# A change to a kernel

A Trainium2 kernel in raw Bass. Each change is traced through the code before it is run; then its result is given, and at the end why.

## The inputs

The reference program's inputs, by name, type and shape:

~~~text
x: float32 [128, 64, 256]
cond_256: float32 [128, 64]
L0_cond_weight: float32 [256]
L0_cond_bias: float32 [256]
L0_cond_lin_w: float32 [256, 64]
L0_cond_lin_b: float32 [256]
L1_cond_attn_gamma_w: float32 [256, 64]
L1_cond_attn_beta_w: float32 [256, 64]
L1_cond_W_q: float32 [256, 256]
L1_cond_W_k: float32 [256, 256]
L1_cond_W_v: float32 [256, 256]
L1_cond_W_o: float32 [256, 256]
L1_cond_attn_alpha_w: float32 [256, 64]
L1_cond_ffn_gamma_w: float32 [256, 64]
L1_cond_ffn_beta_w: float32 [256, 64]
L1_cond_gate_w: float32 [1024, 256]
L1_cond_hidden_w: float32 [1024, 256]
L1_cond_out_w: float32 [256, 1024]
L1_cond_out_b: float32 [256]
L1_cond_ffn_alpha_w: float32 [256, 64]
~~~

## The kernel

This version passes the check below. Parts that the changes do not touch are left out, as marked.

~~~python
from contextlib import ExitStack
import concourse.bass as bass
from concourse import mybir
ALU = mybir.AluOpType
ACT = mybir.ActivationFunctionType
F32 = mybir.dt.float32
F32R = mybir.dt.float32r
AX_X = mybir.AxisListType.X
P = 128
BATCH, SEQ, D = 128, 64, 256
HEADS, DH, HID, COND = 16, 16, 1024, 64
TOKENS = BATCH * SEQ
KT = D // P
HT = HID // P
BLK = 512
TILES = BLK // P
NBLK = TOKENS // BLK
PART = BLK // 2
PSEQ = PART // SEQ
NPART = 2 * NBLK
HALF = P // 2
NC = 4
VW = 2 * DH
SCALE = (HEADS / D) ** 0.5
ROOT_D = D ** -0.5
LN_EPS, RMS_EPS = 1e-5, 1e-6
SHIFT, A_GAMMA, A_BETA, A_ALPHA, F_GAMMA, F_BETA, F_ALPHA = range(7)
WQ, WK, WV, WO = range(4)
LN_W, LN_B, LIN_B, OUT_B = range(4)
RES = 5
FFN_AT = 12
FIRST_SLOT = -8
FFN_STEPS = 4 * NPART
LAST_SLOT = FFN_AT + FFN_STEPS + 2
SPLITS = {-4: (0, 2), -3: (4,), -2: (6,), 1: (5,), 3: (7,), 6: (8,), 9: (1,), 11: (3,), 12: (9,), 13: (10,), 14: (11,)}
SPLIT_ORDER = [c for chunks in SPLITS.values() for c in chunks]
OUT_W_AT = -3
QUAD = 32
def conditioned_block(nc, x, cond_t, mod_w, feat_vecs, attn_w, gate_w, hidden_w, out_w, identity, head_mask, out_t):
    with ExitStack() as ctx:
        def sb(name, shape, dt=F32):
            return ctx.enter_context(nc.sbuf_tensor(name, shape, dt))
        def sem(name):
            return ctx.enter_context(nc.semaphore(name))
        psum = ctx.enter_context(nc.psum_tensor("psum", [P, 8, BLK], F32))
        bank = [psum[:, i] for i in range(8)]
        gate_bank, hidden_bank, y_bank = bank[0], bank[1], bank[2]
        norm_bank, work = bank[1], bank[7]
        turn_bank = [work, gate_bank]
        score_bank = bank[3:7]
        scores = [psum[:, 3:7, 2 * i * P:(2 * i + 1) * P].rearrange("p r (a k) -> p r a k", k=SEQ) for i in range(2)]
        attended_t = psum[:, 3:7, P:2 * P].rearrange("p s (h t) -> p h s t", h=2)
        mod = sb("mod", [P, 7, KT, BATCH])
        vecs = sb("vecs", [P, 4, KT])
        w_sq = sb("w_sq", [P, KT])
        ident = sb("ident", [P, P])
        warm = sb("warm", [P, 2])
        minus_half = sb("minus_half", [P, TILES])
# ... lines 59 to 77 left out
        xn_hi = sb("xn_hi", [P, KT, PART], F32R)
        xn_lo = sb("xn_lo", [P, KT, PART], F32R)
        q_heads = sb("q_heads", [P, 2, KT, PSEQ, SEQ])
        w_raw = sb("w_raw", [P, 4 * KT * D])
        k_heads = sb("k_heads", [P, 2, KT, PSEQ, 2 * SEQ])
        v_diag = sb("v_diag", [P, 2, PSEQ, 2 * NC, VW])
        least = [sb(f"least{i}", [P, 8]) for i in range(2)]
        row_sum = [sb(f"row_sum{i}", [P, 8]) for i in range(2)]
        inv_sum = [sb(f"inv_sum{i}", [P, 8]) for i in range(2)]
        probs = [sb(f"probs{i}", [P, 8 * SEQ]) for i in range(2)]
        probsT = [sb(f"probsT{i}", [P, NC * P]) for i in range(2)]
        att_hi = sb("att_hi", [P, 2, PART], F32R)
        att_lo = sb("att_lo", [P, 2, PART], F32R)
        gated_a = sb("gated_a", [P, KT, PART])
        squares_f = sb("squares_f", [P, KT, PART])
        square_sum_f = sb("square_sum_f", [P, PART])
        normed_f = sb("normed_f", [P, KT, PART])
        xf_hi = [sb(f"xf_hi{i}", [P, KT, PART], F32R) for i in range(2)]
        xf_lo = [sb(f"xf_lo{i}", [P, KT, PART], F32R) for i in range(2)]
# ... lines 97 to 103 left out
        mod_stage = k_heads[0:COND].rearrange("p a b c d -> p (a b c d)")
        cond_sb = probs[0]
        loaded, mod_loaded, attn_loaded = sem("loaded"), sem("mod_loaded"), sem("attn_loaded")
        half_loaded, rest_loaded = sem("half_loaded"), sem("rest_loaded")
# ... lines 108 to 115 left out
        x_normed, x_turned, res_made = sem("x_normed"), sem("x_turned"), sem("res_made")
# ... lines 117 to 119 left out
        gamma_a, scaled_a, xn_a = sem("gamma_a"), sem("scaled_a"), sem("xn_a")
        hi_a, lo_a = sem("hi_a"), sem("lo_a")
        k_mm, k_out, q_mm, q_out, v_mm, v_out = (sem("k_mm"), sem("k_out"), sem("q_mm"), sem("q_out"),
                                                 sem("v_mm"), sem("v_out"))
        scored, least_made = sem("scored"), sem("least_made")
        scores_read, exp_made = sem("scores_read"), sem("exp_made")
        sum_made, inv_sum_made, probs_made = sem("sum_made"), sem("inv_sum_made"), sem("probs_made")
        probs_turned, probsT_out, attended = sem("probs_turned"), sem("probsT_out"), sem("attended")
        att_hi_made, att_lo_made, wo_mm = sem("att_hi_made"), sem("att_lo_made"), sem("wo_mm")
        gated_a_made, resid_made = sem("gated_a_made"), sem("resid_made")
# ... lines 130 to 135 left out
        block = ctx.enter_context(nc.Block())
        def is_part(m):
            return 0 <= m < NPART
        def is_seq(g):
            return 0 <= g < BATCH
        def is_step(f):
            return 0 <= f < FFN_STEPS
        def wide(g):
            return g < FFN_AT
        def is_group(grp):
            return is_part(grp + 2) or is_part(grp - 2)
        def norm_step(s):
            return 3 if s in (-2, -1) else s % PSEQ
        def split_no(c):
            return SPLIT_ORDER.index(c) + 1
        def norm_cols(grp, n):
            return slice(0 if is_part(grp + 2) else 2 * n, 4 * n if is_part(grp - 2) else 2 * n)
        def part_mod(row, m):
            return mod[:, row, :, m * PSEQ:(m + 1) * PSEQ].unsqueeze(3).broadcast_to([P, KT, PSEQ, SEQ])
        def kt_mod(row, kt, m):
            return mod[:, row, kt, m * PSEQ:(m + 1) * PSEQ].unsqueeze(2).broadcast_to([P, PSEQ, SEQ])
        def by_seq(ap):
            return ap.rearrange("p (s t) -> p s t", t=SEQ)
        def kt_by_seq(ap):
            return ap.rearrange("p k (s t) -> p k s t", t=SEQ)
        def res_part(m):
            return x_res[:, m // 2 % RES, :, m % 2 * PART:(m % 2 + 1) * PART]
        def proj_bank(w, m):
            return y_bank if m == 0 and w in (WQ, WV) else work
        def by_kt(ap):
            return ap.rearrange("p (k c) -> p k c", k=KT)
        def mod_bank(i, width):
            return bank[(0, 2, 3, 4)[i // 4]][:, i % 4 * P:i % 4 * P + width]
        def split_cols(w, i):
            return w[:, i].rearrange("p k d -> p (k d)")
        def raw_weight(i):
            return w_raw[:, i * KT * D:(i + 1) * KT * D]
        def ffn_cols(w, c):
            return w[:].rearrange("p w c -> p (w c)")[:, c * BLK:(c + 1) * BLK]
        def raw_cols(c):
            return ffn_raw[c // 4][:, c % 4 * BLK:(c % 4 + 1) * BLK]
        @block.sync
        def _(sp):
            def load_x(b):
                sp.dma_start(xin[b % 2][:], x[b * BLK:(b + 1) * BLK, :].rearrange("(t p) d -> p t d", p=P)
                             ).then_inc(x_loaded[b % 2], 16)
            def load_half(i):
                sp.dma_start(xin[0][:, 2 * i:2 * i + 2], x[i * PART:(i + 1) * PART, :].rearrange("(t p) d -> p t d", p=P)
                             ).then_inc(half_loaded if i == 0 else x_loaded[0], 16)
            def load_mod(first, last, signal):
                sp.dma_start(mod_stage[:, first * D:last * D].rearrange("p (w d) -> p w d", d=D),
                             mod_w[first:last].rearrange("w c d -> c w d")).then_inc(signal, 16)
            def store(m):
                sp.wait_ge(y_made, m + 1)
                sp.dma_start(out_t.rearrange("(k p) c -> p k c", p=P)[:, :, m * PART:(m + 1) * PART], res_part(m)
                             ).then_inc(stored[m // 2 % RES], 16)
# ... lines 192 to 223 left out
        def _(pe):
            def three_pass(out, stat_hi, stat_lo, mov_hi, mov_lo, first, last):
                pe.matmul(out, stat_hi, mov_hi, start=first, stop=False)
                pe.matmul(out, stat_hi, mov_lo, start=False, stop=False)
                return pe.matmul(out, stat_lo, mov_hi, start=False, stop=last)
            def modulation(first, rows):
                for i in range(first * KT, (first + rows) * KT):
                    row, kt = i // KT, i % KT
                    mm = pe.matmul(mod_bank(i, P), mod_stage[:, row * D + kt * P:row * D + (kt + 1) * P],
                                   cond_sb[0:COND, 0:BATCH], start=True, stop=True)
                mm.then_inc(mod_mm, 1)
            def norm_bank_read(j, grp):
                if j == 0 and is_part(grp + 2):
                    pe.wait_ge(res_made, 2 * (grp + 2) + 2)
                if j == 1 and is_group(grp):
                    pe.wait_ge(ms_read, grp + 3)
                if j == 2 and is_part(grp + 2):
                    pe.wait_ge(scaled_a, grp + 3)
                if j == 2 and is_part(grp - 2):
                    pe.wait_ge(scaled_f, grp - 1)
            def norm_bank_free(s):
                norm_bank_read(norm_step(s - 1), (s - 1) // PSEQ)
                if s - FFN_AT >= 1:
                    pe.wait_ge(prod_made, min(s - FFN_AT, FFN_STEPS))
            def turn_x(m):
                pe.wait_ge(x_normed, m + 1)
                for i in range(2):
                    for kt in range(KT):
                        mm = pe.transpose(norm_bank[:, kt * PART + i * P:kt * PART + (i + 1) * P],
                                          xin[m // 2 % 2][:, m % 2 * 2 + i, kt * P:(kt + 1) * P], ident[:])
                mm.then_inc(x_turned, 1)
            def turn_squares(grp):
                if is_part(grp + 2):
                    pe.wait_ge(sq_sum_a, grp + 3)
                    for i in range(2):
                        mm = pe.transpose(norm_bank[:, i * P:(i + 1) * P], square_sum_a[:, i * P:(i + 1) * P], ident[:])
                if is_part(grp - 2):
                    pe.wait_ge(sq_sum_f, grp - 1)
                    for i in range(2):
                        mm = pe.transpose(norm_bank[:, (2 + i) * P:(3 + i) * P], square_sum_f[:, i * P:(i + 1) * P], ident[:])
                mm.then_inc(ms_mm, 1)
            def spread_inverses(grp):
                pe.wait_ge(inv_made, grp + 3)
                cols = norm_cols(grp, 1)
                for i in range(cols.start, cols.stop):
                    mm = pe.transpose(norm_bank[:, i * P:(i + 1) * P], mean_sq[:, i:i + 1].broadcast_to([P, P]),
                                      ident[:])
                mm.then_inc(inv_spread, 1)
            def project(w, m):
                out = proj_bank(w, m)
                for mt in range(KT):
                    for kt in range(KT):
                        mm = three_pass(out[:, mt * PART:(mt + 1) * PART], w_hi[:, w, kt, mt * P:(mt + 1) * P],
                                        w_lo[:, w, kt, mt * P:(mt + 1) * P], xn_hi[:, kt], xn_lo[:, kt],
                                        kt == 0, kt == KT - 1)
                return mm
            def keys(m):
                if m == 0:
                    pe.wait_ge(w_lo_made, 4)
                pe.wait_ge(lo_a, m + 1)
                if m >= 3:
                    pe.wait_ge(gated_a_made, m - 2)
                elif m == 2:
                    pe.wait_ge(v_out, m)
                elif m == 1:
                    pe.wait_ge(k_out, m)
                project(WK, m).then_inc(k_mm, 1)
            def queries(m):
                if m >= 1:
                    pe.wait_ge(k_out, m + 1)
                project(WQ, m).then_inc(q_mm, 1)
            def values(m):
                pe.wait_ge(q_out, m + 1)
                for t in range(2):
                    tok = slice(t * P, (t + 1) * P)
                    for kt in range(KT):
                        mm = three_pass(proj_bank(WV, m)[:, t * D:(t + 1) * D], xn_hi[:, kt, tok], xn_lo[:, kt, tok],
                                        w_hi[:, WV, kt], w_lo[:, WV, kt], kt == 0, kt == KT - 1)
                mm.then_inc(v_mm, 1)
            def attention_out(m):
                pe.wait_ge(att_lo_made, m + 1)
                pe.wait_ge(v_out, min(m + 3, NPART))
                if m + 3 > NPART:
                    pe.wait_ge(gated_a_made, m)
                for mt in range(KT):
                    for hh in range(2):
                        mm = three_pass(work[:, mt * PART:(mt + 1) * PART], w_hi[:, WO, hh, mt * P:(mt + 1) * P],
                                        w_lo[:, WO, hh, mt * P:(mt + 1) * P], att_hi[:, hh], att_lo[:, hh],
                                        hh == 0, hh == 1)
                mm.then_inc(wo_mm, 1)
            def score_banks_free(s):
                if is_seq(s - 1):
                    pe.wait_ge(scores_read, s)
                if s % PSEQ == 0 and is_part(s // PSEQ - 2):
                    pe.wait_ge(att_lo_made, s // PSEQ - 1)
            def score(g):
# ... lines 320 to 324 left out
                for kt in range(KT):
                    for r in range(4):
                        rows = slice(r * QUAD, (r + 1) * QUAD)
                        mm = pe.matmul(score_bank[r][kt * SEQ:(kt + 1) * SEQ, g % 2 * 2 * P:(g % 2 * 2 + 1) * P], q_heads[rows, m % 2, kt, j],
                                       k_heads[rows, m % 2, kt, j], start=True, stop=True)
                mm.then_inc(scored, 1)
            def turn_bank_free(g):
                grp = (g + 2) // PSEQ
                if g % 2 == 1:
                    if g + 1 - FFN_AT >= 1:
                        pe.wait_ge(act_made, g + 1 - FFN_AT)
                elif g == 0:
                    pe.wait_ge(k_out, 2)
                elif g == 2:
                    pe.wait_ge(v_out, 2)
                elif g % PSEQ == 2:
                    pe.wait_ge(gated_a_made, grp - 1)
                elif is_part(grp + 1):
                    pe.wait_ge(q_out, grp + 2)
                if g >= 2:
                    pe.wait_ge(probsT_out, g - 1)
            def turn_probs(g):
                pe.wait_ge(probs_made, g + 1)
                turn_bank_free(g)
                for r in range(4):
                    mm = pe.transpose(turn_bank[g % 2][:, r * P:(r + 1) * P], probs[g % 2][:, r * P:(r + 1) * P],
                                      ident[:])
                mm.then_inc(probs_turned, 1)
            def turn_copied(s):
                if s % 2 == 0 and is_seq(s - 2):
                    pe.wait_ge(probsT_out, s - 1)
            def times_values(g):
                m, j = g // PSEQ, g % PSEQ
                if j == 0:
                    pe.wait_ge(v_out, m + 1)
                pe.wait_ge(probsT_out, g + 1)
                for hh in range(2):
                    for c in range(NC):
                        at = (2 * hh + c % 2) * P + c // 2 * SEQ
                        mm = pe.matmul(score_bank[j][c * VW:(c + 1) * VW, (2 + hh) * SEQ:(3 + hh) * SEQ],
                                       v_diag[:, m % 2, j, 2 * c + hh], probsT[g % 2][:, at:at + SEQ],
                                       start=True, stop=True)
                mm.then_inc(attended, 1)
            def up(out, which, t, m):
                for kt in range(KT):
                    cols = slice(kt * HID + t * P, kt * HID + (t + 1) * P)
                    mm = three_pass(out, ffn_hi[:, which, cols], ffn_lo[:, which, cols], xf_hi[m % 2][:, kt],
                                    xf_lo[m % 2][:, kt], kt == 0, kt == KT - 1)
                return mm
            def gate(f):
                m, q = f // PSEQ, f % PSEQ
# ... lines 376 to 383 left out
                if f % 2 == 0 and is_seq(f + FFN_AT - 1):
                    pe.wait_ge(probsT_out, f + FFN_AT)
                for u in range(2):
                    mm = up(gate_bank[:, u * PART:(u + 1) * PART], 0, 2 * q + u, m)
                mm.then_inc(gate_mm, 1)
            def hidden(f):
                m, q = f // PSEQ, f % PSEQ
                if f >= 1:
                    pe.wait_ge(prod_made, f)
                norm_bank_read(norm_step(f + FFN_AT), (f + FFN_AT) // PSEQ)
                for u in range(2):
                    mm = up(hidden_bank[:, u * PART:(u + 1) * PART], 1, 2 * q + u, m)
                mm.then_inc(hidden_mm, 1)
            def down(f):
                m, q = f // PSEQ, f % PSEQ
# ... lines 399 to 403 left out
                for mt in range(KT):
                    for u in range(2):
                        cols = slice((2 * q + u) * D + mt * P, (2 * q + u) * D + (mt + 1) * P)
                        tok = slice(u * PART, (u + 1) * PART)
                        out = y_bank[:, mt * PART:(mt + 1) * PART]
                        hi = prod_hi[f % 2][:, tok]
                        pe.matmul(out, ffn_hi[:, 2, cols], hi, start=q == 0 and mt == 0 and u == 0, stop=False)
                        pe.matmul(out, ffn_hi[:, 2, cols], prod_lo[f % 2][:, tok], start=False, stop=False)
                        mm = pe.matmul(out, ffn_lo[:, 2, cols], hi, start=False,
                                       stop=q == 3 and mt == KT - 1 and u == 1)
                mm.then_inc(out_mm, 1)
            pe.wait_ge(mod_loaded, 16 * 2)
            modulation(SHIFT, 2)
            pe.wait_ge(loaded, 16 * 3)
            pe.wait_ge(consts_set, 1)
            for s in range(FIRST_SLOT, LAST_SLOT):
                grp, j, f = s // PSEQ, s % PSEQ, s - FFN_AT
                if s % 2 == 0:
                    for g in (s - 2, s - 1):
                        if is_seq(g):
                            turn_probs(g)
                    score_banks_free(s)
                    for g in (s - 4, s - 3):
                        if is_seq(g):
                            times_values(g)
                    for g in (s, s + 1):
                        if is_seq(g):
                            score(g)
                if s == 0:
                    spread_inverses(-1)
                    values(0)
                    norm_bank_read(2, -1)
                if s % 2 == 0 or s < 0:
                    norm_bank_free(s)
# ... lines 438 to 454 left out
                    queries(grp + 1)
                if s == FIRST_SLOT + 5:
                    turn_squares(grp)
                if j == 2 and 2 <= grp + 1 < NPART:
                    values(grp + 1)
                if s == 1:
                    keys(1)
                if s == 2:
                    queries(1)
                if s == 3:
                    values(1)
                if j == 3 and is_part(grp - 1):
                    attention_out(grp - 1)
                if j == 1 and is_group(grp) and s >= 0:
                    norm_bank_free(s)
                    turn_squares(grp)
                if is_step(f):
                    gate(f)
                    hidden(f)
# ... lines 474 to 476 left out
        def _(dve):
            def token_stats(b, t):
                if t == 0:
                    dve.wait_ge(x_loaded[b % 2], 16 * (b // 2 + 1))
                    if b >= 1:
                        dve.wait_ge(var_made, b + 1)
                op = dve.bn_stats(stats[:, t], xin[b % 2][:, t])
                if t == TILES - 1:
                    op.then_inc(stats_made, 1)
# ... lines 486 to 500 left out
            def half_stats(i):
                dve.wait_ge(half_loaded if i == 0 else x_loaded[0], 16)
                for t in (2 * i, 2 * i + 1):
                    op = dve.bn_stats(stats[:, t], xin[0][:, t])
                op.then_inc(stats_made, 1)
                merge_stats(0, i + 1, slice(2 * i, 2 * i + 2))
            def normalise_half(b, i, no):
                dve.wait_ge(rstd_made, no)
                for t in (2 * i, 2 * i + 1):
                    op = dve.tensor_scalar(xin[b][:, t], xin[b][:, t], mean[b][:, t:t + 1], rstd[b][:, t:t + 1],
                                           ALU.subtract, ALU.mult)
                op.then_inc(x_normed, 1)
# ... lines 513 to 524 left out
                                             op0=ALU.mult, op1=ALU.add).then_inc(res_made, 1)
            def find_least(g):
                dve.wait_ge(scored, g + 2 - g % 2)
                if g >= 2:
                    dve.wait_ge(scores_read, g - 1)
                dve.tensor_reduce(least[g % 2][:].rearrange("p (r a) -> p r a", r=4), scores[g % 2], AX_X, ALU.min
                                  ).then_inc(least_made, 1)
            def centre(g):
                dve.wait_ge(least_made, g + 1)
                if g >= 2:
                    dve.wait_ge(probs_turned, g - 1)
                dve.tensor_tensor(probs[g % 2][:].rearrange("p (r a k) -> p r a k", r=4, k=SEQ), scores[g % 2],
                                  least[g % 2][:].rearrange("p (r a) -> p r a", r=4).unsqueeze(3)
                                  .broadcast_to([P, 4, 2, SEQ]), ALU.subtract).then_inc(scores_read, 1)
            def invert_sums(g):
                if wide(g):
                    dve.wait_ge(exp_made, sum(wide(i) for i in range(g + 1)))
                else:
                    dve.wait_ge(scores_read, g + 1)
                dve.tensor_reduce(row_sum[g % 2][:], probs[g % 2][:].rearrange("p (h k) -> p h k", k=SEQ), AX_X,
                                  ALU.add).then_inc(sum_made, 1)
                dve.wait_ge(sum_made, g + 1)
                if g >= 2:
                    dve.wait_ge(probs_made, g - 1)
                dve.reciprocal(inv_sum[g % 2][:], row_sum[g % 2][:]).then_inc(inv_sum_made, 1)
            def attended_lo(m):
                dve.wait_ge(att_hi_made, m + 1)
                dve.tensor_tensor(kt_by_seq(att_lo[:]), attended_t, kt_by_seq(att_hi[:].bitcast(F32)), ALU.subtract
                                  ).then_inc(att_lo_made, 1)
            def gate_attention(m):
                if m == 0:
                    dve.wait_ge(mod_out, 4)
                dve.wait_ge(wo_mm, m + 1)
                if m >= 1:
                    dve.wait_ge(resid_made, m)
                dve.tensor_tensor(kt_by_seq(gated_a[:]), kt_by_seq(by_kt(work)), part_mod(A_ALPHA, m), ALU.mult
                                  ).then_inc(gated_a_made, 1)
            def mean_squares_out(grp):
# ... lines 563 to 570 left out
            def scale_by_rms(normed, first):
                return dve.tensor_tensor(normed[:], normed[:],
                                         norm_bank[:, first:first + PART].unsqueeze(1).broadcast_to([P, KT, PART]),
                                         ALU.mult)
            def scale_a(m):
                dve.wait_ge(inv_spread, m + 1)
                dve.wait_ge(gamma_a, m + 1)
                scale_by_rms(normed_a, 0).then_inc(scaled_a, 1)
            def scale_f(m):
                dve.wait_ge(inv_spread, m + 5)
                dve.wait_ge(gamma_f, m + 1)
                scale_by_rms(normed_f, PART).then_inc(scaled_f, 1)
            def ffn_split_lo(m):
                dve.wait_ge(hi_f, m + 1)
                dve.tensor_tensor(xf_lo[m % 2][:], normed_f[:], xf_hi[m % 2][:].bitcast(F32), ALU.subtract
                                  ).then_inc(lo_f, 1)
            def activate(f):
                dve.wait_ge(tanh_made, f + 1)
                if f >= 1:
                    dve.wait_ge(prod_made, f)
                dve.scalar_tensor_tensor(out=act_gate, in0=tanh[:], scalar=1.0, in1=gate_bank,
                                         op0=ALU.add, op1=ALU.mult).then_inc(act_made, 1)
            def product(f):
                dve.wait_ge(act_made, f + 1)
                dve.wait_ge(hidden_mm, f + 1)
                if f >= 1:
                    dve.wait_ge(prod_lo_made, f)
                dve.tensor_tensor(prod, hidden_bank, act_gate, ALU.mult).then_inc(prod_made, 1)
            def product_lo(f):
                dve.wait_ge(prod_hi_made, f + 1)
                if f >= 2:
                    dve.wait_ge(out_mm, f - 1)
                dve.tensor_tensor(prod_lo[f % 2][:], prod, prod_hi[f % 2][:].bitcast(F32), ALU.subtract
                                  ).then_inc(prod_lo_made, 1)
            def gate_part(m, mt):
                return dve.scalar_tensor_tensor(out=by_seq(gated_f[:, mt]),
                                                in0=by_seq(y_bank[:, mt * PART:(mt + 1) * PART]),
                                                scalar=vecs[:, OUT_B, mt:mt + 1], in1=kt_mod(F_ALPHA, mt, m),
                                                op0=ALU.add, op1=ALU.mult)
            def gate_ffn(m):
                dve.wait_ge(out_mm, PSEQ * (m + 1))
                if m >= 1:
                    dve.wait_ge(y_made, m)
                for mt in range(KT):
                    op = gate_part(m, mt)
                op.then_inc(gated_f_made, 1)
# ... lines 617 to 624 left out
            def split_ffn_weights(c):
                dve.wait_ge(ffn_hi_made, split_no(c))
                dve.scalar_tensor_tensor(out=ffn_cols(ffn_lo, c), in0=raw_cols(c), scalar=1.0 if c < 8 else 0.5,
                                         in1=ffn_cols(ffn_hi, c).bitcast(F32), op0=ALU.mult, op1=ALU.subtract
                                         ).then_inc(ffn_lo_made, 1)
            def split_attention_weights(w):
                dve.wait_ge(w_hi_made, w + 1)
                dve.tensor_tensor(split_cols(w_lo, w), raw_weight(w), split_cols(w_hi, w).bitcast(F32), ALU.subtract
                                  ).then_inc(w_lo_made, 1)
# ... lines 634 to 648 left out
            for s in range(FIRST_SLOT, LAST_SLOT):
                grp, j, f = s // PSEQ, s % PSEQ, s - FFN_AT
                if j == 1 and 0 <= grp - 4 < NPART - 1:
                    gate_ffn(grp - 4)
# ... lines 653 to 657 left out
                    product_lo(f - 1)
                if s % 2 == 0:
                    for g in (s, s + 1):
                        if is_seq(g):
                            find_least(g)
                            if wide(g):
                                centre(g)
                    if s == 0:
                        scale_a(1)
                    for g in (s, s + 1):
                        if is_seq(g) and wide(g):
                            invert_sums(g)
                if s == FIRST_SLOT + 2:
                    scale_a(0)
                if j == 0 and is_part(grp + 2):
                    make_residual(grp + 2)
                if j == 2 and s >= 0 and is_part(grp + 2):
                    scale_a(grp + 2)
                if j == 2 and is_part(grp - 2):
                    scale_f(grp - 2)
                if is_seq(s) and not wide(s):
                    invert_sums(s)
                if j == 2 and is_part(grp - 1):
                    attended_lo(grp - 1)
                if j == 3 and is_part(grp - 1):
                    gate_attention(grp - 1)
                if s == FIRST_SLOT + 1:
                    normalise_half(0, 1, 2)
                    split_attention_weights(WQ)
                    split_attention_weights(WK)
# ... lines 688 to 709 left out
        def _(act):
            def square_a(m):
                act.wait_ge(res_made, 2 * m + 2)
                if m >= 1:
                    act.wait_ge(sq_sum_a, m)
                act.activation(squares_a[:], res_part(m), ACT.Square, scale=ROOT_D).then_inc(squared_a, 1)
            def square_f(m):
                act.wait_ge(resid_made, m + 1)
                if m >= 1:
                    act.wait_ge(sq_sum_f, m)
                act.activation(squares_f[:], res_part(m), ACT.Square, scale=ROOT_D).then_inc(squared_f, 1)
            def split_hi_a(m):
                act.wait_ge(xn_a, m + 1)
                if m >= 1:
                    act.wait_ge(v_mm, m)
                act.activation(xn_hi[:], normed_a[:], ACT.Copy).then_inc(hi_a, 1)
            def split_hi_f(m):
                act.wait_ge(xn_f, m + 1)
                if m >= 2:
                    act.wait_ge(hidden_mm, PSEQ * (m - 1))
                act.activation(xf_hi[m % 2][:], normed_f[:], ACT.Copy).then_inc(hi_f, 1)
            def keys_out(m):
                act.wait_ge(k_mm, m + 1)
                if m >= 2:
                    act.wait_ge(scored, PSEQ * (m - 1))
                for a in range(2):
                    op = act.activation(k_heads[:, m % 2, :, :, a * SEQ:(a + 1) * SEQ], kt_by_seq(by_kt(work)),
                                        ACT.Copy, scale=pair[:, a:a + 1])
                op.then_inc(k_out, 1)
            def queries_out(m):
                act.wait_ge(q_mm, m + 1)
                if m >= 2:
                    act.wait_ge(scored, PSEQ * (m - 1))
                act.activation(q_heads[:, m % 2].rearrange("p k s t -> p (k s t)"), proj_bank(WQ, m), ACT.Copy, scale=-SCALE
                               ).then_inc(q_out, 1)
            def values_out(m):
                act.wait_ge(v_mm, m + 1)
                if m >= 2:
                    act.wait_ge(attended, PSEQ * (m - 1))
                for s in range(2):
                    for ho in range(2):
                        src = proj_bank(WV, m)[s * HALF:(s + 1) * HALF].rearrange("p (t c w) -> p t c w", t=2, w=VW)
                        dst = v_diag[ho * HALF:(ho + 1) * HALF, m % 2].rearrange("p (t s) c w -> p t s c w", s=2)
                        op = act.activation(dst[:, :, s, :, ho * DH:(ho + 1) * DH],
                                            src[:, :, :, ho * DH:(ho + 1) * DH], ACT.Copy)
                op.then_inc(v_out, 1)
            def score_minima_found(g):
                act.wait_ge(least_made, g + 2)
                if wide(g):
                    act.wait_ge(scores_read, g + 2)
            def exponentials(g):
                if wide(g):
                    act.wait_ge(scores_read, g + 1)
                    act.activation(probs[g % 2][:], probs[g % 2][:], ACT.Exp, scale=-1.0).then_inc(exp_made, 1)
                    return
                score_minima_found(g - g % 2)
                if g % PSEQ == 3 and is_part(g // PSEQ - 1):
                    act.wait_ge(att_lo_made, g // PSEQ)
                if g >= 2:
                    act.wait_ge(probs_turned, g - 1)
                for h in range(8):
                    op = act.activation(probs[g % 2][:, h * SEQ:(h + 1) * SEQ], scores[g % 2][:, h // 2, h % 2], ACT.Exp,
                                        bias=least[g % 2][:, h:h + 1], scale=-1.0)
                op.then_inc(scores_read, 1)
            def probs_out(g):
                act.wait_ge(probs_turned, g + 1)
                if g >= 2:
                    act.wait_ge(attended, g - 1)
                act.activation(probsT[g % 2][:], turn_bank[g % 2], ACT.Copy).then_inc(probsT_out, 1)
            def attended_hi(m):
                g = PSEQ * (m + 1) + 2
                act.wait_ge(attended, PSEQ * (m + 1))
                if is_seq(g):
                    score_minima_found(g)
                if m >= 1:
                    act.wait_ge(wo_mm, m)
                act.activation(kt_by_seq(att_hi[:]), attended_t, ACT.Copy).then_inc(att_hi_made, 1)
            def half_tanh(f):
                act.wait_ge(gate_mm, f + 1)
                if f >= 1:
                    act.wait_ge(act_made, f)
                act.activation(tanh[:], gate_bank, ACT.Tanh, scale=0.5).then_inc(tanh_made, 1)
            def product_hi(f):
                act.wait_ge(prod_made, f + 1)
                if f >= 2:
                    act.wait_ge(out_mm, f - 1)
                act.activation(prod_hi[f % 2][:], prod, ACT.Copy).then_inc(prod_hi_made, 1)
            def split_ffn_weights(c):
                if c == 0:
                    act.wait_ge(ffn_loaded, 32)
                if c == 8:
                    act.wait_ge(out_w_loaded, 16)
                act.activation(ffn_cols(ffn_hi, c), raw_cols(c), ACT.Copy,
                               scale=1.0 if c < 8 else 0.5).then_inc(ffn_hi_made, 1)
            def mod_rows(rows, first):
                width = (rows.stop - rows.start) * KT * P
                act.activation(mod[:, rows].rearrange("p w k s -> p (w k s)"), mod_bank(first, width), ACT.Copy
                               ).then_inc(mod_out, 1)
            def split_attention_weights():
                act.wait_ge(attn_loaded, 16)
                for w in (WQ, WK, WV, WO):
                    act.activation(split_cols(w_hi, w), raw_weight(w), ACT.Copy).then_inc(w_hi_made, 1)
            act.wait_ge(consts_set, 1)
            act.activation(warm[:, 1:2], warm[:, 0:1], ACT.Tanh)
# ... lines 814 to 816 left out
                op = act.activation(mod[:, SHIFT, kt], mod_bank(kt, P), ACT.Tanh, bias=vecs[:, LIN_B, kt:kt + 1])
            op.then_inc(mod_out, 1)
            mod_rows(slice(A_GAMMA, A_GAMMA + 1), 2)
            act.wait_ge(v_cleared, 1)
            act.wait_ge(pairs_made, 1)
            for s in range(FIRST_SLOT, LAST_SLOT):
                grp, j, f = s // PSEQ, s % PSEQ, s - FFN_AT
                if s % 2 == 0:
                    for g in (s - 2, s - 1):
                        if is_seq(g):
                            probs_out(g)
                if j == 0 and is_part(grp - 2):
                    square_f(grp - 2)
                if s == FIRST_SLOT or s == FIRST_SLOT + PSEQ:
                    square_a(grp + 2)
                if s == FIRST_SLOT:
                    split_attention_weights()
                    act.wait_ge(mod_mm, 2)
                    mod_rows(slice(A_BETA, A_ALPHA + 1), 4)
                if s == FIRST_SLOT + 3:
                    split_hi_a(0)
                    act.wait_ge(mod_mm, 3)
                    act.activation(mod[:, F_GAMMA:F_BETA + 1].rearrange("p w k s -> p (w k s)"),
                                   mod_bank(8, 4 * P), ACT.Copy)
                    mod_rows(slice(F_ALPHA, F_ALPHA + 1), 12)
                if s % 2 == 0 and is_seq(s):
                    exponentials(s)
                    if wide(s + 1):
                        exponentials(s + 1)
                if s == 0:
                    split_hi_a(1)
                    values_out(0)
                if j == 0 and s >= 0 and is_part(grp + 2):
                    square_a(grp + 2)
                if j == 2 and is_part(grp - 1):
                    attended_hi(grp - 1)
                for c in SPLITS.get(s, ()):
                    if s < 0:
                        split_ffn_weights(c)
                if j == 0 and is_part(grp + 1) and grp != 0:
                    keys_out(grp + 1)
                if j == 1 and is_part(grp + 1) and grp != 0:
                    queries_out(grp + 1)
                if j == 2 and 2 <= grp + 1 < NPART:
                    values_out(grp + 1)
                if s == 1:
                    keys_out(1)
                if s == 2:
                    queries_out(1)
                if j == 3 and s >= 0 and is_part(grp + 2):
                    split_hi_a(grp + 2)
                if j == 3 and is_part(grp - 2):
                    split_hi_f(grp - 2)
                if s == 3:
                    values_out(1)
                if is_step(f):
                    half_tanh(f)
                if s % 2 == 0 and is_seq(s + 1) and not wide(s + 1):
                    exponentials(s + 1)
                if is_step(f):
# ... lines 877 to 881 left out
        def _(pool):
            def token_rstd(b):
                pool.wait_ge(var_made, b + 2)
                pool.tensor_tensor(rstd[b % 2][:], rstd[b % 2][:], minus_half[:], ALU.pow).then_inc(rstd_made, 1)
            def half_rstd(i):
                tiles = slice(2 * i, 2 * i + 2)
                pool.wait_ge(var_made, i + 1)
                pool.tensor_tensor(rstd[0][:, tiles], rstd[0][:, tiles], minus_half[:, tiles], ALU.pow
                                   ).then_inc(rstd_made, 1)
            def inverse_rms(grp):
                pool.wait_ge(ms_out, grp + 3)
                cols = norm_cols(grp, 1)
                pool.tensor_tensor(mean_sq[:, cols], mean_sq[:, cols], minus_half[:, cols], ALU.pow
                                   ).then_inc(inv_made, 1)
            def sum_squares_a(m):
                pool.wait_ge(squared_a, m + 1)
                if m >= 1:
                    pool.wait_ge(ms_mm, m)
                pool.tensor_tensor(square_sum_a[:], squares_a[:, 0], squares_a[:, 1], ALU.add).then_inc(sq_sum_a, 1)
            def sum_squares_f(m):
                pool.wait_ge(squared_f, m + 1)
                if m >= 1:
                    pool.wait_ge(ms_mm, m + 4)
                pool.tensor_tensor(square_sum_f[:], squares_f[:, 0], squares_f[:, 1], ALU.add).then_inc(sq_sum_f, 1)
            def apply_gamma_a(m):
                if m == 0:
                    pool.wait_ge(mod_out, 2)
                pool.wait_ge(res_made, 2 * m + 2)
                if m >= 1:
                    pool.wait_ge(lo_a, m)
                pool.tensor_tensor(kt_by_seq(normed_a[:]), kt_by_seq(res_part(m)), part_mod(A_GAMMA, m), ALU.mult
                                   ).then_inc(gamma_a, 1)
            def apply_beta_a(m):
                if m == 0:
                    pool.wait_ge(mod_out, 3)
                pool.wait_ge(scaled_a, m + 1)
                pool.tensor_tensor(kt_by_seq(normed_a[:]), kt_by_seq(normed_a[:]), part_mod(A_BETA, m), ALU.add
                                   ).then_inc(xn_a, 1)
            def split_lo_a(m):
                pool.wait_ge(hi_a, m + 1)
                pool.tensor_tensor(xn_lo[:], normed_a[:], xn_hi[:].bitcast(F32), ALU.subtract).then_inc(lo_a, 1)
            def apply_gamma_f(m):
                if m == 0:
                    pool.wait_ge(mod_out, 4)
                pool.wait_ge(resid_made, m + 1)
                if m >= 1:
                    pool.wait_ge(lo_f, m)
                pool.tensor_tensor(kt_by_seq(normed_f[:]), kt_by_seq(res_part(m)), part_mod(F_GAMMA, m), ALU.mult
                                   ).then_inc(gamma_f, 1)
            def apply_beta_f(m):
                pool.wait_ge(scaled_f, m + 1)
                pool.tensor_tensor(kt_by_seq(normed_f[:]), kt_by_seq(normed_f[:]), part_mod(F_BETA, m), ALU.add
                                   ).then_inc(xn_f, 1)
            def normalise_tokens(b, t):
                if t == 0:
                    pool.wait_ge(rstd_made, b + 2)
                op = pool.tensor_scalar(xin[b % 2][:, t], xin[b % 2][:, t], mean[b % 2][:, t:t + 1],
                                        rstd[b % 2][:, t:t + 1], ALU.subtract, ALU.mult)
                if t % 2 == 1:
                    op.then_inc(x_normed, 1)
            def normalise_probs(g):
                pool.wait_ge(inv_sum_made, g + 1)
                by_head = probs[g % 2][:].rearrange("p (h k) -> p h k", k=SEQ)
                pool.tensor_tensor(by_head, by_head, inv_sum[g % 2][:].unsqueeze(2).broadcast_to([P, 8, SEQ]), ALU.mult
                                   ).then_inc(probs_made, 1)
            def add_attention(m):
                pool.wait_ge(gated_a_made, m + 1)
                pool.tensor_tensor(res_part(m), res_part(m), gated_a[:], ALU.add).then_inc(resid_made, 1)
            def add_ffn(m):
                pool.wait_ge(gated_f_made, m + 1)
                pool.tensor_tensor(res_part(m), res_part(m), gated_f, ALU.add).then_inc(y_made, 1)
            pool.memset(warm[:], 1.0 / D)
            pool.memset(minus_half[:], -0.5).then_inc(consts_set, 1)
            pool.memset(v_diag[:], 0.0).then_inc(v_cleared, 1)
            pool.wait_ge(consts_set, 1)
            half_rstd(0)
            for s in range(FIRST_SLOT, LAST_SLOT):
                grp, j, f = s // PSEQ, s % PSEQ, s - FFN_AT
                if s == 0:
                    apply_beta_a(1)
                for g in (s, s + 1):
                    if s % 2 == 0 and is_seq(g) and wide(g):
                        normalise_probs(g)
                if s == 0:
                    split_lo_a(1)
                if s == FIRST_SLOT or s == FIRST_SLOT + PSEQ:
                    sum_squares_a(grp + 2)
                    if s == FIRST_SLOT:
                        half_rstd(1)
                    apply_gamma_a(grp + 2)
                if j == 0 and is_part(grp - 2):
                    sum_squares_f(grp - 2)
                    apply_gamma_f(grp - 2)
                if j == 0 and s >= 0 and is_part(grp + 2):
                    apply_gamma_a(grp + 2)
                    sum_squares_a(grp + 2)
                if j == 1 and is_group(grp):
                    inverse_rms(grp)
                if j == 2 and is_part(grp - 2):
                    apply_beta_f(grp - 2)
                if j == 2 and is_part(grp + 2) and s != -2:
                    apply_beta_a(grp + 2)
                if is_seq(s) and not wide(s):
                    normalise_probs(s)
                if j == 3 and is_part(grp + 2) and s != -1:
                    split_lo_a(grp + 2)
                if j == 3 and is_part(grp - 1):
                    add_attention(grp - 1)
                if j == 0 and grp % 2 == 1 and 1 <= (grp + 3) // 2 < NBLK:
                    token_rstd((grp + 3) // 2)
# ... lines 992 to 995 left out
def kernel(**inputs):
# ... lines 997 to 1024 left out
    for name, v in arrays.items():
        v = np.ascontiguousarray(v)
        feeds[f"{name}_dram"] = v
        args.append(nc.dram_tensor(f"{name}_dram", v.shape, mb.dt.from_np(v.dtype), kind="ExternalInput").ap())
    args.append(nc.dram_tensor("out_t_dram", (D, TOKENS), F32, kind="ExternalOutput").ap())
# ... lines 1030 to 1034 left out
~~~

## The check

Each version is built for the chip and then run in the instruction-level simulator with its race detector on. The run must end, and the outputs must be finite and agree with the reference within bounds. A version can fail by a data race, a semaphore race, a deadlock, NaN or inf, wrong values, a read of memory that it has not written, or a refusal by the build. The simulator fills memory that was never written with NaN and refuses most reads of bytes that still belong to an earlier tile.

## Change 1, to the kernel above

~~~diff
--- before.py
+++ after.py
@@ -46,7 +46,6 @@
         bank = [psum[:, i] for i in range(8)]
         gate_bank, hidden_bank, y_bank = bank[0], bank[1], bank[2]
         norm_bank, work = bank[1], bank[7]
-        turn_bank = [work, gate_bank]
         score_bank = bank[3:7]
         scores = [psum[:, 3:7, 2 * i * P:(2 * i + 1) * P].rearrange("p r (a k) -> p r a k", k=SEQ) for i in range(2)]
         attended_t = psum[:, 3:7, P:2 * P].rearrange("p s (h t) -> p h s t", h=2)
@@ -84,7 +83,7 @@
         least = [sb(f"least{i}", [P, 8]) for i in range(2)]
         row_sum = [sb(f"row_sum{i}", [P, 8]) for i in range(2)]
         inv_sum = [sb(f"inv_sum{i}", [P, 8]) for i in range(2)]
-        probs = [sb(f"probs{i}", [P, 8 * SEQ]) for i in range(2)]
+        probs = [sb(f"probs{i}", [P, 8 * SEQ]) for i in range(4)]
         probsT = [sb(f"probsT{i}", [P, NC * P]) for i in range(2)]
         att_hi = sb("att_hi", [P, 2, PART], F32R)
         att_lo = sb("att_lo", [P, 2, PART], F32R)
@@ -142,6 +141,8 @@
             return 0 <= f < FFN_STEPS
         def wide(g):
             return g < FFN_AT
+        def turn_bank(g):
+            return gate_bank if g % 2 else y_bank if wide(g) else work
         def is_group(grp):
             return is_part(grp + 2) or is_part(grp - 2)
         def norm_step(s):
@@ -334,9 +335,9 @@
                     if g + 1 - FFN_AT >= 1:
                         pe.wait_ge(act_made, g + 1 - FFN_AT)
                 elif g == 0:
-                    pe.wait_ge(k_out, 2)
-                elif g == 2:
-                    pe.wait_ge(v_out, 2)
+                    pe.wait_ge(v_out, 1)
+                elif wide(g):
+                    pass
                 elif g % PSEQ == 2:
                     pe.wait_ge(gated_a_made, grp - 1)
                 elif is_part(grp + 1):
@@ -347,11 +348,11 @@
                 pe.wait_ge(probs_made, g + 1)
                 turn_bank_free(g)
                 for r in range(4):
-                    mm = pe.transpose(turn_bank[g % 2][:, r * P:(r + 1) * P], probs[g % 2][:, r * P:(r + 1) * P],
+                    mm = pe.transpose(turn_bank(g)[:, r * P:(r + 1) * P], probs[g % 4][:, r * P:(r + 1) * P],
                                       ident[:])
                 mm.then_inc(probs_turned, 1)
             def turn_copied(s):
-                if s % 2 == 0 and is_seq(s - 2):
+                if s % 2 == 0 and is_seq(s - 2) and not wide(s - 2):
                     pe.wait_ge(probsT_out, s - 1)
             def times_values(g):
                 m, j = g // PSEQ, g % PSEQ
@@ -420,7 +421,7 @@
                 grp, j, f = s // PSEQ, s % PSEQ, s - FFN_AT
                 if s % 2 == 0:
                     for g in (s - 2, s - 1):
-                        if is_seq(g):
+                        if is_seq(g) and not wide(s):
                             turn_probs(g)
                     score_banks_free(s)
                     for g in (s - 4, s - 3):
@@ -461,6 +462,9 @@
                     keys(1)
                 if s == 2:
                     queries(1)
+                if s % 2 == 0 and 0 < s < FFN_AT:
+                    turn_probs(s - 2)
+                    turn_probs(s - 1)
                 if s == 3:
                     values(1)
                 if j == 3 and is_part(grp - 1):
@@ -531,9 +535,9 @@
                                   ).then_inc(least_made, 1)
             def centre(g):
                 dve.wait_ge(least_made, g + 1)
-                if g >= 2:
-                    dve.wait_ge(probs_turned, g - 1)
-                dve.tensor_tensor(probs[g % 2][:].rearrange("p (r a k) -> p r a k", r=4, k=SEQ), scores[g % 2],
+                if g >= 4:
+                    dve.wait_ge(probs_turned, g - 3)
+                dve.tensor_tensor(probs[g % 4][:].rearrange("p (r a k) -> p r a k", r=4, k=SEQ), scores[g % 2],
                                   least[g % 2][:].rearrange("p (r a) -> p r a", r=4).unsqueeze(3)
                                   .broadcast_to([P, 4, 2, SEQ]), ALU.subtract).then_inc(scores_read, 1)
             def invert_sums(g):
@@ -541,7 +545,7 @@
                     dve.wait_ge(exp_made, sum(wide(i) for i in range(g + 1)))
                 else:
                     dve.wait_ge(scores_read, g + 1)
-                dve.tensor_reduce(row_sum[g % 2][:], probs[g % 2][:].rearrange("p (h k) -> p h k", k=SEQ), AX_X,
+                dve.tensor_reduce(row_sum[g % 2][:], probs[g % 4][:].rearrange("p (h k) -> p h k", k=SEQ), AX_X,
                                   ALU.add).then_inc(sum_made, 1)
                 dve.wait_ge(sum_made, g + 1)
                 if g >= 2:
@@ -664,9 +668,6 @@
                                 centre(g)
                     if s == 0:
                         scale_a(1)
-                    for g in (s, s + 1):
-                        if is_seq(g) and wide(g):
-                            invert_sums(g)
                 if s == FIRST_SLOT + 2:
                     scale_a(0)
                 if j == 0 and is_part(grp + 2):
@@ -675,6 +676,9 @@
                     scale_a(grp + 2)
                 if j == 2 and is_part(grp - 2):
                     scale_f(grp - 2)
+                for g in (s, s + 1):
+                    if s % 2 == 0 and is_seq(g) and wide(g):
+                        invert_sums(g)
                 if is_seq(s) and not wide(s):
                     invert_sums(s)
                 if j == 2 and is_part(grp - 1):
@@ -760,22 +764,21 @@
             def exponentials(g):
                 if wide(g):
                     act.wait_ge(scores_read, g + 1)
-                    act.activation(probs[g % 2][:], probs[g % 2][:], ACT.Exp, scale=-1.0).then_inc(exp_made, 1)
+                    act.activation(probs[g % 4][:], probs[g % 4][:], ACT.Exp, scale=-1.0).then_inc(exp_made, 1)
                     return
                 score_minima_found(g - g % 2)
                 if g % PSEQ == 3 and is_part(g // PSEQ - 1):
                     act.wait_ge(att_lo_made, g // PSEQ)
-                if g >= 2:
-                    act.wait_ge(probs_turned, g - 1)
+                act.wait_ge(probs_turned, g - 3)
                 for h in range(8):
-                    op = act.activation(probs[g % 2][:, h * SEQ:(h + 1) * SEQ], scores[g % 2][:, h // 2, h % 2], ACT.Exp,
+                    op = act.activation(probs[g % 4][:, h * SEQ:(h + 1) * SEQ], scores[g % 2][:, h // 2, h % 2], ACT.Exp,
                                         bias=least[g % 2][:, h:h + 1], scale=-1.0)
                 op.then_inc(scores_read, 1)
             def probs_out(g):
                 act.wait_ge(probs_turned, g + 1)
                 if g >= 2:
                     act.wait_ge(attended, g - 1)
-                act.activation(probsT[g % 2][:], turn_bank[g % 2], ACT.Copy).then_inc(probsT_out, 1)
+                act.activation(probsT[g % 2][:], turn_bank(g), ACT.Copy).then_inc(probsT_out, 1)
             def attended_hi(m):
                 g = PSEQ * (m + 1) + 2
                 act.wait_ge(attended, PSEQ * (m + 1))
@@ -823,9 +826,9 @@
                 grp, j, f = s // PSEQ, s % PSEQ, s - FFN_AT
                 if s % 2 == 0:
                     for g in (s - 2, s - 1):
-                        if is_seq(g):
+                        if is_seq(g) and not wide(s):
                             probs_out(g)
-                if j == 0 and is_part(grp - 2):
+                if j == 0 and is_part(grp - 2) and not wide(s):
                     square_f(grp - 2)
                 if s == FIRST_SLOT or s == FIRST_SLOT + PSEQ:
                     square_a(grp + 2)
@@ -848,6 +851,8 @@
                     values_out(0)
                 if j == 0 and s >= 0 and is_part(grp + 2):
                     square_a(grp + 2)
+                if j == 0 and is_part(grp - 2) and wide(s):
+                    square_f(grp - 2)
                 if j == 2 and is_part(grp - 1):
                     attended_hi(grp - 1)
                 for c in SPLITS.get(s, ()):
@@ -863,6 +868,9 @@
                     keys_out(1)
                 if s == 2:
                     queries_out(1)
+                if s % 2 == 0 and 0 < s < FFN_AT:
+                    probs_out(s - 2)
+                    probs_out(s - 1)
                 if j == 3 and s >= 0 and is_part(grp + 2):
                     split_hi_a(grp + 2)
                 if j == 3 and is_part(grp - 2):
@@ -941,7 +949,7 @@
                     op.then_inc(x_normed, 1)
             def normalise_probs(g):
                 pool.wait_ge(inv_sum_made, g + 1)
-                by_head = probs[g % 2][:].rearrange("p (h k) -> p h k", k=SEQ)
+                by_head = probs[g % 4][:].rearrange("p (h k) -> p h k", k=SEQ)
                 pool.tensor_tensor(by_head, by_head, inv_sum[g % 2][:].unsqueeze(2).broadcast_to([P, 8, SEQ]), ALU.mult
                                    ).then_inc(probs_made, 1)
             def add_attention(m):
@@ -959,6 +967,10 @@
                 grp, j, f = s // PSEQ, s % PSEQ, s - FFN_AT
                 if s == 0:
                     apply_beta_a(1)
+                if j == 0 and 0 <= s < FFN_AT:
+                    sum_squares_a(grp + 2)
+                if j == 2 and 0 <= s < FFN_AT:
+                    apply_beta_a(grp + 2)
                 for g in (s, s + 1):
                     if s % 2 == 0 and is_seq(g) and wide(g):
                         normalise_probs(g)
@@ -974,12 +986,13 @@
                     apply_gamma_f(grp - 2)
                 if j == 0 and s >= 0 and is_part(grp + 2):
                     apply_gamma_a(grp + 2)
-                    sum_squares_a(grp + 2)
+                    if not wide(s):
+                        sum_squares_a(grp + 2)
                 if j == 1 and is_group(grp):
                     inverse_rms(grp)
                 if j == 2 and is_part(grp - 2):
                     apply_beta_f(grp - 2)
-                if j == 2 and is_part(grp + 2) and s != -2:
+                if j == 2 and is_part(grp + 2) and s != -2 and not 0 <= s < FFN_AT:
                     apply_beta_a(grp + 2)
                 if is_seq(s) and not wide(s):
                     normalise_probs(s)
~~~

### Trace

1. Hunks in order.
 - The `turn_bank` list goes; a function gives gate_bank for odd g, y_bank for even g < 12, work for even g >= 12.
 - `probs` grows from 2 to 4 buffers (2 x 2048 B more per partition), indexed g % 4.
 - `turn_bank_free`: g == 0 waits v_out 1; other wide even g drop their bank wait.
 - `turn_copied` skips its wait for wide(s - 2).
 - PE turns g = 0..9 late in slots 2..10; g = 10, 11 stay at the head of slot 12.
 - `centre` and narrow `exponentials` wait probs_turned g - 3.
 - DVE `invert_sums` moves after make_residual, scale_a and scale_f.
 - ACT moves probs_out later in slots 2..10, and square_f(0) after square_a in slot 8.
 - Pool moves sum_squares_a and apply_beta_a ahead of normalise_probs in slots 0..11.

2. Do the turns count correctly? Slot 2 turns 0, 1, and slot 10 turns 8, 9. Slot 12 has `not wide(s)` true and turns 10, 11; slot 14 turns 12, 13. ACT uses the same conditions. Each g appears once, in order, so probs_turned and probsT_out reach g + 1 at g.

3. Who else touches y_bank? Q and V projections for m = 0 do, and modulation chunks 4..7 before them. turn_probs(0) waits v_out 1. That increment comes from values_out(0), after queries_out(0) and mod_rows on in-order ACT. g = 2 waits probsT_out 1, the copy of g = 0 from the same bank. The last wide use is g = 10. down(0) is the next writer, and gate(0) first waits `probsT_out, f + FFN_AT` = 12, past copy 11. This also protects gate_bank after g = 11.

4. Is work safe without those waits? No wide turn writes it. keys(1) waits k_out 1, queries(1) k_out 2, values(1) q_out 2, keys(2) v_out 2, keys(3) gated_a_made 1. g = 12 at slot 14 takes grp = 3, j = 2 and waits q_out 5; turn_copied(14) waits probsT_out 13.

5. Four probs buffers: centre(4) waits probs_turned 1, so the transpose of g = 0 is complete, and that followed probs_made 1. centre(11) waits 8, releasing probs[3] from g = 7. exponentials(12) waits 9, releasing probs[0] from g = 8. A middle narrow g = 50 waits 47, releasing g = 46; the last, g = 127, waits 124, releasing g = 123. cond_sb is still probs[0]; its PE reads precede scored 2 on in-order PE.

6. Does the looser wait expose row_sum? reduce(g) overwrites what reciprocal(g - 2) read. invert_sums(g - 1) waits sum_made g, incremented by reduce(g - 1), which is behind reciprocal(g - 2) in the VectorE queue; the Trainium skill page on VectorE says the next op does not start until the pipe empties. inv_sum has its own `probs_made, g - 1`. least is guarded by scores_read g - 1 in find_least.

7. Banks 3 to 6: times_values follows score_banks_free(s), so scores_read >= s. attended_hi waits for both minima and, when wide, both centres. The PSUM page's rule is by bank and quadrant; these waits keep PE, ACT and DVE apart. The late turns use banks 0 and 2 only.

8. Deadlock, slot 0. Pool runs apply_beta_a(1), then sum_squares_a(2), which needs squared_a 3. ACT reaches square_a(2) after exponentials 0 and 1, split_hi_a(1) (xn_a 2, already issued) and values_out(0). res_made 6 comes from DVE make_residual(2), now ahead of invert_sums. None needs normalise_probs(0).

9. Slot 2: apply_beta_a(2) needs scaled_a 3, from spread_inverses(0) and gamma_a 3. PE spreads before its late turns, and DVE scales before invert_sums(2). Slot 4: centre(5) needs probs_turned 2, from slot 2, fed by Pool slot 0; square_a(3) follows. times_values(1) needs probsT_out 2, copied by ACT in slot 2. probs_out(2) needs attended 1, from slot 4's head.

10. Slot 8: sum_squares_a(4) needs square_a(4), now before square_f(0), behind centre(9) with probs_turned 6 from slot 6. resid_made 1 comes from Pool slot 7. Slot 10: scale_a(4) and scale_f(0) precede invert_sums(10), so Pool's early apply_beta_a(4) is fed. Slot 12: turn_probs(10) needs probs_made 11 from Pool slot 10; probs_out(10) needs attended 9, from the same PE slot. No cycle appears.

11. Which implied orders left with the removed waits? scale_a(2) reads norm_bank in slot 2, and a turn_x(3) would overwrite it around slot 4. norm_bank_free(4) computes norm_step(3) = 3 and waits for nothing. Before, turn_probs(2) at the head of slot 4 waited v_out 2. values_out(1) follows split_hi_a(2), which waits xn_a 3, hence scaled_a 3. That cover has moved late. keys(2) waits lo_a 3, which implies the same, but its place relative to turn_x(3) is in left-out lines. This stays open and cannot be called a fault from printed lines.

12. Do later groups lose it too? Slot 8 waits att_lo_made 1; attended_lo(0) is behind scale_a(3) in the VectorE queue. Slot 12 waits att_lo_made 2, behind scale_f(0). Both are covered, so only slot 4 is in doubt.

13. Legality and space: transposes write 512 fp32 columns of one bank, and ACT reads PSUM into SBUF, both allowed. GpSimd touches SBUF only. The 4 KiB growth cannot be totalled, since allocations are left out.

14. Weighing: counts, buffers and cycles close on printed waits. The riskiest new access is the even wide transpose in y_bank, closed by `pe.wait_ge(v_out, 1)` and gate(0)'s probsT_out wait. The one residue is turn_x(3) against scale_a(2) in norm_bank, a data race if the unseen order puts it before keys(2). The forecast is a pass, with a race as the main alternative.

Verdict before the run: it passes the check (chance of passing: 62 in 100).

### Result

The version failed with a data race.

~~~text
PsumBankConflict: PSUM bank conflict (core 0): PE WRITE(psum) and the earlier DVE READ(psum) both use PSUM bank 1, partitions 0-31, and nothing orders them: the earlier instruction is DVE instruction #80 and engine PE is only synchronized with DVE instructions through #79.
Prior Instruction I-11250 : DVE TensorTensor wait:S[gamma_a]>=3 out=[dt.float32@normed_a_set:[[512, 128], [1, 512]]] in=[dt.float32@normed_a_set:[[512, 128], [1, 512]], dt.float32@psum_set+512:[[4096, 128], [0, 2], [1, 256]]] op=AluOpType.mult  update:S[scaled_a]++1
Current Instruction I-389 :  PE Matmult wait:S[x_normed]>=4 out=[dt.float32@psum_set+512:[[4096, 128], [1, 128]]] in=[dt.float32@ident_set:[[128, 128], [1, 128]], dt.float32@xin1_set+512:[[1024, 128], [1, 128]]] start_tensor_calc=True stop_tensor_calc=True is_transpose=True tile_size=(128, 128) tile_position=(0, 0) 
~~~

## Trying a fix

Step 11 found it: PE I-389, waiting only for `x_normed` 4, is turn_x(3) writing bank 1, while DVE #80 (I-11250) is scale_a(2), whose `scaled_a` 3 PE never awaits. `norm_bank_free` must supply that wait; slots 8 and 12 get it too.

~~~diff
--- before.py
+++ after.py
@@ -245,4 +245,6 @@
             def norm_bank_free(s):
                 norm_bank_read(norm_step(s - 1), (s - 1) // PSEQ)
+                if s % PSEQ == 0 and 0 < s <= FFN_AT:
+                    norm_bank_read(2, s // PSEQ - 1)
                 if s - FFN_AT >= 1:
                     pe.wait_ge(prod_made, min(s - FFN_AT, FFN_STEPS))
~~~

Slot 4 now waits `scaled_a` 3 before the transposes. PE issued spread_inverses(0) in slot 2 and DVE scales before invert_sums(2), so no cycle forms. Slots 8 and 12 wait for 4 and 5, plus `scaled_f` 1, already implied by att_lo_made. No buffer grows. The remaining risk is a later race in left-out lines that this stop hid; a pass is more likely. Chance of passing: 84 in 100.

The patched version passed the check.

The run confirms that the waits in `norm_bank_free` remove the race and that no second fault or deadlock follows; the patched version was not run on a chip. The patch cures the fault and keeps every part of the change. The order it adds in slot 4 stood in the kernel before the change. The waits at slots 8 and 12 repeat order already implied, and no run tested them alone. The try says that PE never awaits `scaled_a` 3; that is true only up to I-389, since `hidden(2)` in slot 14 waits `scaled_a` 6. The try also rests on left-out lines: the calls of `turn_x(3)` and `spread_inverses(0)` are not printed, so their slots are inferred from the printed waits and the message.

## Why change 1 failed

The deciding rule is that two engines may not use one PSUM bank and quadrant with no order between them; the Trainium skill's PSUM page states it.

Before the change, `turn_probs(2)` at the head of slot 4 waited `v_out` >= 2. `values_out(1)` follows `split_hi_a(2)` on ACT, which needs `xn_a` 3, and so the scaling was done.

By that page an overlap on a chip raises `PSUM_COLLISION`, and colliding reads mostly return wrong data. The order is missing there too; whether the two overlap in time is not run.

The trace in hindsight. Step 11 found the exact pair, `turn_x(3)` against `scale_a(2)`, and the lost `v_out` 2 cover, then set it aside because `keys(2)` might come first. The printed `norm_bank_free(s)` under `if s % 2 == 0 or s < 0` is the guard for the next use of that bank, and at s = 4 it waits for nothing. That should have outweighed the doubt. Step 14 then named `y_bank` as the riskiest access and forecast a pass.

Step 12 holds: slots 8 and 12 are covered.

Step 6 named a queue order that the checker accepts, but its ground was too strong. It used the pipe-empty sentence, while the same VectorE page says an op that is not held can start earlier. The wait that the change loosened, `probs_turned` g - 1 in `centre(g)`, had implied that the reciprocal of g - 2 was complete. The patched version keeps this looser order, and the checker accepted it; a chip is not run.

To carry over. When a change moves work past a bank-free guard, or moves or drops a wait of the engine that uses the bank next, evaluate that guard slot by slot and list which readers of other banks the dropped wait covered indirectly. Where a guard comes out empty, as at s = 4 here, and another engine may still be using the bank, some other wait must give the order, directly or by implication, before the next use.
